# Start-up reordering: first weight loads moved ahead of the index tables, destination-row broadcast and accumulator zeroing moved on the Scalar queue, start-up waits regrouped

A Trainium2 kernel in raw Bass, reviewed for correctness before it was run.

## The reference

~~~python
import numpy as np
import jax
import jax.numpy as jnp
def _softmax(x, axis=-1):
    return jax.nn.softmax(x, axis=axis)
def _gelu(x):
    return jax.nn.gelu(x, approximate=True)
def _silu(x):
    return jax.nn.silu(x)
def _sigmoid(x):
    return jax.nn.sigmoid(x)
def _layernorm(x, axis=-1, eps=1e-05):
    m = jnp.mean(x, axis=axis, keepdims=True)
    v = jnp.var(x, axis=axis, keepdims=True)
    return (x - m) / jnp.sqrt(v + eps)
def _scatter_add(tgt, idx, src, axis=0):
    return tgt.at[idx].add(src)
def _segment_sum(src, seg, n):
    return jax.ops.segment_sum(src, seg, n)
kernel_name = 'mk_gnn_resnorm_d2_gnn_r32_39a6f3'
def setup_inputs(seed: int=0):
    np.random.seed(seed)
    _w = jnp.asarray
    def _rec_inputs():
        import jax
        import jax.numpy as jnp
        _gk = jax.random.key(seed)
        x = -7.329e-05 + 0.9999 * jax.random.normal(jax.random.fold_in(_gk, 1), (10000, 512), jnp.float32)
        _s = jax.random.randint(jax.random.fold_in(_gk, 2), (2500,), 0, 10000, jnp.int32)
        _d = jax.random.randint(jax.random.fold_in(_gk, 3), (2500,), 0, 10000, jnp.int32)
        _loop = jnp.arange(10000, dtype=jnp.int32)
        src = jnp.concatenate([_s, _d, _loop])
        dst = jnp.concatenate([_d, _s, _loop])
        _o = jnp.argsort(dst, stable=True)
        src = src[_o]
        dst = dst[_o]
        return (x, src, dst)
    x, src, dst = _rec_inputs()
    def _L0_gnn_setup():
        import jax, jax.numpy as jnp
        import numpy as np
        N_NODES = 3125
        N_EDGES = 25600
        D = 512
        L = 3
        LN_EPS = 1e-05
        key = jax.random.key(seed)
        ks = jax.random.split(key, 8)
        x = jax.random.normal(ks[0], (N_NODES, D), dtype=jnp.float32)
        edge_index = jax.random.randint(ks[1], (2, N_EDGES), 0, N_NODES, dtype=jnp.int32)
        scale = 1.0 / np.sqrt(D)
        W_l = jax.random.normal(ks[2], (L, D, D), dtype=jnp.float32) * scale
        W_r = jax.random.normal(ks[3], (L, D, D), dtype=jnp.float32) * scale
        b = jax.random.normal(ks[4], (L, D), dtype=jnp.float32) * 0.01
        ln_g = jnp.ones((L, D), dtype=jnp.float32)
        ln_b = jnp.zeros((L, D), dtype=jnp.float32)
        return {'x': x, 'edge_index': edge_index, 'W_l': W_l, 'W_r': W_r, 'b': b, 'ln_g': ln_g, 'ln_b': ln_b}
    _L0_gnn_all = _L0_gnn_setup()
    _L0_gnn_in = {k: v for k, v in _L0_gnn_all.items() if k in ('W_l', 'W_r', 'b', 'ln_g', 'ln_b')}
    del _L0_gnn_all
    def _L1_gnn_setup():
        import jax, jax.numpy as jnp
        import numpy as np
        N, E, DM, H, DFF = (625, 20000, 512, 8, 64)
        DK = DM // H
        def _layernorm(x, g, b, eps=1e-05):
            mu = jnp.mean(x, axis=-1, keepdims=True)
            var = jnp.mean(jnp.square(x - mu), axis=-1, keepdims=True)
            return (x - mu) * jax.lax.rsqrt(var + eps) * g + b
        key = jax.random.key(seed)
        ks = jax.random.split(key, 12)
        s = 0.02
        h = jax.random.normal(ks[0], (N, DM), dtype=jnp.float32)
        src = jax.random.randint(ks[1], (E,), 0, N, dtype=jnp.int32)
        dst = jnp.sort(jax.random.randint(ks[2], (E,), 0, N, dtype=jnp.int32))
        return {'h': h, 'src': src, 'dst': dst, 'Wq': jax.random.normal(ks[3], (DM, DM), dtype=jnp.float32) * s, 'Wk': jax.random.normal(ks[4], (DM, DM), dtype=jnp.float32) * s, 'Wv': jax.random.normal(ks[5], (DM, DM), dtype=jnp.float32) * s, 'Wo': jax.random.normal(ks[6], (DM, DM), dtype=jnp.float32) * s, 'ln1_g': jnp.ones((DM,), jnp.float32), 'ln1_b': jnp.zeros((DM,), jnp.float32), 'ln2_g': jnp.ones((DM,), jnp.float32), 'ln2_b': jnp.zeros((DM,), jnp.float32), 'W1': jax.random.normal(ks[7], (DM, DFF), dtype=jnp.float32) * s, 'b1': jnp.zeros((DFF,), jnp.float32), 'W2': jax.random.normal(ks[8], (DFF, DM), dtype=jnp.float32) * s, 'b2': jnp.zeros((DM,), jnp.float32)}
    _L1_gnn_all = _L1_gnn_setup()
    _L1_gnn_in = {k: v for k, v in _L1_gnn_all.items() if k in ('Wq', 'Wk', 'Wv', 'Wo', 'ln1_g', 'ln1_b', 'ln2_g', 'ln2_b', 'W1', 'b1', 'W2', 'b2')}
    del _L1_gnn_all
    return {'x': x, 'src': src, 'dst': dst, 'L0_gnn_W_l': _L0_gnn_in['W_l'], 'L0_gnn_W_r': _L0_gnn_in['W_r'], 'L0_gnn_b': _L0_gnn_in['b'], 'L0_gnn_ln_g': _L0_gnn_in['ln_g'], 'L0_gnn_ln_b': _L0_gnn_in['ln_b'], 'L1_gnn_Wq': _L1_gnn_in['Wq'], 'L1_gnn_Wk': _L1_gnn_in['Wk'], 'L1_gnn_Wv': _L1_gnn_in['Wv'], 'L1_gnn_Wo': _L1_gnn_in['Wo'], 'L1_gnn_ln1_g': _L1_gnn_in['ln1_g'], 'L1_gnn_ln1_b': _L1_gnn_in['ln1_b'], 'L1_gnn_ln2_g': _L1_gnn_in['ln2_g'], 'L1_gnn_ln2_b': _L1_gnn_in['ln2_b'], 'L1_gnn_W1': _L1_gnn_in['W1'], 'L1_gnn_b1': _L1_gnn_in['b1'], 'L1_gnn_W2': _L1_gnn_in['W2'], 'L1_gnn_b2': _L1_gnn_in['b2']}
def reference(x, src, dst, L0_gnn_W_l, L0_gnn_W_r, L0_gnn_b, L0_gnn_ln_g, L0_gnn_ln_b, L1_gnn_Wq, L1_gnn_Wk, L1_gnn_Wv, L1_gnn_Wo, L1_gnn_ln1_g, L1_gnn_ln1_b, L1_gnn_ln2_g, L1_gnn_ln2_b, L1_gnn_W1, L1_gnn_b1, L1_gnn_W2, L1_gnn_b2):
    import jax
    import jax.numpy as jnp
    def _L0_gnn_ref(x, edge_index, W_l, W_r, b, ln_g, ln_b):
        import jax, jax.numpy as jnp
        import numpy as np
        N_NODES = 3125
        N_EDGES = 25600
        D = 512
        L = 3
        LN_EPS = 1e-05
        src = edge_index[0]
        tgt = edge_index[1]
        n = x.shape[0]
        cnt = jax.ops.segment_sum(jnp.ones((src.shape[0],), x.dtype), tgt, num_segments=n)
        inv_cnt = (1.0 / jnp.maximum(cnt, 1.0))[:, None]
        for i in range(W_l.shape[0]):
            x_in = x
            agg = jax.ops.segment_sum(x[src], tgt, num_segments=n) * inv_cnt
            h = agg @ W_l[i].T + x @ W_r[i].T + b[i]
            mu = jnp.mean(h, axis=-1, keepdims=True)
            var = jnp.mean(jnp.square(h - mu), axis=-1, keepdims=True)
            h = (h - mu) * jax.lax.rsqrt(var + LN_EPS) * ln_g[i] + ln_b[i]
            h = jax.nn.relu(h)
            x = h + x_in
        return x
    def _L1_gnn_ref(h, src, dst, Wq, Wk, Wv, Wo, ln1_g, ln1_b, ln2_g, ln2_b, W1, b1, W2, b2):
        import jax, jax.numpy as jnp
        import numpy as np
        N, E, DM, H, DFF = (625, 20000, 512, 8, 64)
        DK = DM // H
        def _layernorm(x, g, b, eps=1e-05):
            mu = jnp.mean(x, axis=-1, keepdims=True)
            var = jnp.mean(jnp.square(x - mu), axis=-1, keepdims=True)
            return (x - mu) * jax.lax.rsqrt(var + eps) * g + b
        n = h.shape[0]
        q = (h @ Wq).reshape(n, H, DK)
        k = (h @ Wk).reshape(n, H, DK)
        v = (h @ Wv).reshape(n, H, DK)
        e = jnp.einsum('ehd,ehd->eh', k[src], q[dst]) / np.sqrt(DK).astype(np.float32)
        m = jax.ops.segment_max(e, dst, num_segments=n)
        ex = jnp.exp(e - m[dst])
        z = jax.ops.segment_sum(ex, dst, num_segments=n)
        attn = ex / z[dst]
        a = jax.ops.segment_sum(attn[:, :, None] * v[src], dst, num_segments=n)
        a = a.reshape(n, DM)
        o = a @ Wo
        x = _layernorm(h + o, ln1_g, ln1_b)
        f = jax.nn.relu(x @ W1 + b1) @ W2 + b2
        return _layernorm(x + f, ln2_g, ln2_b)
    edge_index = jnp.stack([src, dst])
    x = _layernorm(x + _L0_gnn_ref(x, edge_index, L0_gnn_W_l, L0_gnn_W_r, L0_gnn_b, L0_gnn_ln_g, L0_gnn_ln_b), axis=-1)
    x = _layernorm(x + _L1_gnn_ref(x, src, dst, L1_gnn_Wq, L1_gnn_Wk, L1_gnn_Wv, L1_gnn_Wo, L1_gnn_ln1_g, L1_gnn_ln1_b, L1_gnn_ln2_g, L1_gnn_ln2_b, L1_gnn_W1, L1_gnn_b1, L1_gnn_W2, L1_gnn_b2), axis=-1)
    return x
_drawn_inputs = setup_inputs
def setup_inputs(seed=0):
    import zlib
    import numpy as np
    out = dict(_drawn_inputs(seed))
    spreads = {'L0_gnn_ln_g': (1.0, 0.2),
     'L0_gnn_ln_b': (0.0, 0.1),
     'L1_gnn_ln1_g': (1.0, 0.2),
     'L1_gnn_ln1_b': (0.0, 0.1),
     'L1_gnn_ln2_g': (1.0, 0.2),
     'L1_gnn_ln2_b': (0.0, 0.1),
     'L1_gnn_b1': (0.0, 0.8),
     'L1_gnn_b2': (0.0, 0.1)}
    factors = {'L0_gnn_b': 8.0, 'L1_gnn_Wq': 8.0, 'L1_gnn_Wk': 8.0}
    for name, (base, spread) in spreads.items():
        noise = np.random.default_rng([zlib.crc32(name.encode()), seed]).standard_normal(out[name].shape)
        drawn = base * np.exp(spread * noise) if base else spread * noise
        out[name] = jnp.asarray(drawn.astype(out[name].dtype))
    for name, factor in factors.items():
        out[name] = (out[name] * factor).astype(out[name].dtype)
    return out
~~~

## The kernel before

This version passed the check below.

Parts that the change does not touch are left out, as marked.

~~~python
import numpy as np
import concourse.bass as bass
from concourse import mybir
from contextlib import ExitStack
F32 = mybir.dt.float32
F32R = mybir.dt.float32r
I32 = mybir.dt.int32
ALU = mybir.AluOpType
ACT = mybir.ActivationFunctionType
AX = mybir.AxisListType
P = 128
D = 512
KC = D // P
NODES, EDGES = 10000, 15000
LAYERS, HEADS, DFF = 3, 8, 64
DK = D // HEADS
TS, CB = 8, 12
CS = 4
CU = CB // CS
TT = max(-(-NODES // (P * TS)), -(-EDGES // (P * CB)))
TILES, CHUNKS = TT * TS, TT * CB
NP, EP = TILES * P, CHUNKS * P
AW = D + HEADS
SKIP = 1 << 15
EPS = 1e-5
AHEAD0 = 2 * CB + 3
FAR = 1.0e38
def in_turns(eng, units, stages):
    stages = [(stage, lag, rate[0] if rate else 1) for stage, lag, *rate in stages]
    late = max(-(-lag // (units * rate)) for _, lag, rate in stages)
    def turn(i, guard):
        for unit in range(units):
            for j in range(max(rate for _, _, rate in stages)):
                for stage, lag, rate in stages:
                    at, item = divmod(unit * rate + j - lag, units * rate)
                    if j >= rate or (guard and not 0 <= i + at < TT):
                        continue
                    stage(i + at if guard or at else i, item)
# ... lines 39 to 44 left out
def wait(eng, semaphore, count):
    if not isinstance(count, int) or count > 0:
        eng.wait_ge(semaphore, count)
def build(nc, t, out):
    ctx = ExitStack()
    with ctx:
        def sem(name):
            return ctx.enter_context(nc.semaphore(name))
        def ring(name, n):
            return [sem(f"{name}{i}") for i in range(n)]
        def dram(name, shape, dt=F32):
            return nc.dram_tensor(name, shape, dt, kind="Internal").ap()
        xs = dram("xs", [NP, D])
        agg = dram("agg", [NP, AW])
        lrows = dram("lrows", [CHUNKS, AW])
        hs = dram("hs", [NP, D])
        qs = dram("qs", [NP, D])
# ... lines 62 to 66 left out
        def sb(name, shape, dt=F32):
            size = int(np.prod(shape[1:])) * mybir.dt.size(dt)
            top[0] = -(-top[0] // 32) * 32
            tensor = nc.alloc_sbuf_tensor_at(name, shape, dt, offset=top[0])
            top[0] += size
            return tensor
        ident = sb("ident", [P, P])
        dst_bc = sb("dst_bc", [P, EP], I32)
        src_i = sb("src_i", [P, CHUNKS], I32)
        dst_i = sb("dst_i", [P, CHUNKS], I32)
        dst_f = sb("dst_f", [P, CHUNKS])
        nxt_i = sb("nxt_i", [P, CHUNKS], I32)
        same = sb("same", [P, CHUNKS])
        put_i = sb("put_i", [P, CHUNKS], I32)
        get_now = sb("get_now", [P, CB], I32)
        get_now2 = sb("get_now2", [P, CB], I32)
        put_now = sb("put_now", [P, CB], I32)
        inv_n = sb("inv_n", [P, TILES])
        eps = sb("eps", [P, 1])
        ends_i = sb("ends_i", [CHUNKS, 4], I32)
        ends_f = sb("ends_f", [CHUNKS, 4])
        first_bc = sb("first_bc", [CHUNKS, CHUNKS], I32)
        last_bc = sb("last_bc", [CHUNKS, CHUNKS], I32)
        carry_m = sb("carry_m", [CHUNKS, CHUNKS])
        back_m = sb("back_m", [CHUNKS, CHUNKS])
# ... lines 92 to 94 left out
        onesf = sb("onesf", [P, P])
        drow = sb("drow", [CHUNKS, P], I32)
        e_all = sb("e_all", [P, CHUNKS, HEADS])
        shared = top[0]
        G = sb("G", [P, CS, D])
        Ghi = sb("Ghi", [P, CS, D], F32R)
        Glo = sb("Glo", [P, CS, D], F32R)
        E = sb("E", [P, CS, P], F32R)
        O = sb("O", [P, CS, AW])
        lr = sb("lr", [CHUNKS, AW])
        fx = sb("fx", [CHUNKS, AW])
        fy = sb("fy", [CHUNKS, AW])
        edges_end = top[0]
        zx = sb("zx", [P, 4, D])
# ... lines 109 to 120 left out
        alo = sb("alo", [P, 2, D], F32R)
        ain = sb("ain", [P, 4, AW])
        zin = sb("zin", [P, 4, D])
        inv = sb("inv", [P, 2])
# ... lines 125 to 179 left out
        top[0] = shared
        d_a = sb("d_a", [P, 4, AW])
        d_z = sb("d_z", [P, 4, 2, HEADS])
        d_h = sb("d_h", [P, 4, D])
# ... lines 184 to 204 left out
        b1c = sb("b1c", [DFF, 1])
        b1s = sb("b1s", [DFF, 1])
        ln1_b = sb("ln1_b", [P, KC])
        assert top[0] <= weights + 16 * KC * D
        top[0] = weights + 20 * KC * D
        d_o = sb("d_o", [P, 4, D])
        assert top[0] <= weights + 24 * KC * D
        assert d_end <= weights, (d_end, weights)
        top[0] = rows_end
        d_h2 = sb("d_h2", [P, 4, D])
        top[0] = rows_end
        zero = sb("zero", [P, 4, AW])
        assert top[0] <= nc.sbuf_usable_end
        bank = [ctx.enter_context(nc.psum_tensor(f"bank{i}", [P, 512], F32)) for i in range(8)]
        idx_in, tables, zero_set, zeroed, prep = map(sem, ("idx_in", "tables", "zero_set", "zeroed", "prep"))
        src_in, eps_set = sem("src_in"), sem("eps_set")
        pool_go, dve_go = sem("pool_go"), sem("dve_go")
        w_in, w_hi, w_lo = map(sem, ("w_in", "w_hi", "w_lo"))
        r_in = sem("r_in")
        gathered, scattered, lrow_out = ring("gathered", CS), ring("scattered", CS), ring("lrow_out", CS)
        z_in, z_out, zr_in = ring("z_in", 4), ring("z_out", 4), ring("zr_in", 4)
        b_in, z_tp, z_hi, z_lo, z_mm, z_ev, get2_set = map(
            sem, ("b_in", "z_tp", "z_hi", "z_lo", "z_mm", "z_ev", "get2_set"))
        get_set, put_set, hi_done, lo_done, eq_done, summed, out_main, out_extra = map(
            sem, ("get_set", "put_set", "hi_done", "lo_done", "eq_done", "summed", "out_main", "out_extra"))
        lr_in, carried, fix_in, fixed, fix_out = map(sem, ("lr_in", "carried", "fix_in", "fixed", "fix_out"))
        ring8, ring4, store4 = ring("ring8", 8), ring("ring4", 4), ring("store4", 4)
        xr_in = ring("xr_in", 4)
        inv_max, inv_done, an_done, tposed, nhi, nlo, mm_done, h_done = map(
            sem, ("inv_max", "inv_done", "an_done", "tposed", "nhi", "nlo", "mm_done", "h_done"))
        bn, ag, var_d, sd_done, rc, rs_done, nrm, g_mul, g_add, y_done = map(
            sem, ("bn", "ag", "var_d", "sd_done", "rc", "rs_done", "nrm", "g_mul", "g_add", "y_done"))
        h_out, qk_out = ring("h_out", 4), ring("qk_out", 4)
        a_add, q_ev, k_ev = map(sem, ("a_add", "q_ev", "k_ev"))
        kq_in = ring("kq_in", CS)
        v_tp, v_hid, v_lod, v_mm, v_out, b_mul, b_red = map(sem, ("v_tp", "v_hid", "v_lod", "v_mm", "v_out", "b_mul", "b_red"))
        m_step, m_pe, m_act, ends_out, ends_in = map(sem, ("m_step", "m_pe", "m_act", "ends_out", "ends_in"))
        gx_done, ex_split, b2_split, b1_mm, b1_sum = map(sem, ("gx_done", "ex_split", "b2_split", "b1_mm", "b1_sum"))
        h2_in = ring("h2_in", 4)
        f_tp, f_t, f_1, f_r, f_2 = map(sem, ("f_tp", "f_t", "f_1", "f_r", "f_2"))
        s2_done, s3_done, o_done, nrm2, g_mul2, g_add2 = map(
            sem, ("s2_done", "s3_done", "o_done", "nrm2", "g_mul2", "g_add2"))
        ln2 = [sem(f"ln2_{n}") for n in ("bn", "ag", "var", "sd", "rc", "rs")]
        ln3 = [sem(f"ln3_{n}") for n in ("bn", "ag", "var", "sd", "rc", "rs")]
        ln1 = [bn, ag, var_d, sd_done, rc, rs_done]
        def ahead(l):
            return 3 if l else AHEAD0
        A0, D0 = LAYERS * TILES, (LAYERS + 1) * TILES
        XR_D = LAYERS * 2 * TT
        R4_A = LAYERS * 2 * TT * 16
        R4_D = R4_A + 2 * TT * 32
        ST_V, ST_D = LAYERS * 2 * TT, (LAYERS + 1) * 2 * TT
        def rows(i, s):
            return bass.ds((i * TS + s) * P, P)
        block = ctx.enter_context(nc.Block())
        @block.sync
        def _(eng):
            eng.dma_start(src_i[:, :], t["src_cols"]).then_inc(src_in, 16)
            for tile, name in ((dst_i, "dst_cols"), (nxt_i, "next_cols"), (ends_i, "ends"),
                               (drow, "dst_rows")):
                eng.dma_start(tile[:, :], t[name]).then_inc(idx_in, 16)
            eng.dma_start(first_bc[:, :], t["first_row"].broadcast_to([CHUNKS, CHUNKS])).then_inc(idx_in, 16)
            eng.dma_start(last_bc[:, :], t["last_row"].broadcast_to([CHUNKS, CHUNKS])).then_inc(idx_in, 16)
            eng.dma_start(dst_bc[:, :], t["dst_row"].broadcast_to([P, EP])).then_inc(idx_in, 16)
            def save_last_row(a, i, s):
                g = (a * TT + i) * CB + s
                eng.wait_ge(out_main, g + 1)
                eng.wait_ge(out_extra, g + 1)
                eng.dma_start(lrows[bass.ds(i * CB + s, 1), :], O[P - 1:P, s % CS, :]).then_inc(lrow_out[s % CS], 16)
            def carries(a):
                for s in range(CS):
                    eng.wait_ge(lrow_out[s], 16 * CU * TT * (a + 1))
                eng.dma_start(lr[:, :], lrows).then_inc(lr_in, 16)
                eng.wait_ge(fix_out, 16 * (a + 1))
            second = [t["L0_WrT"][l] for l in range(LAYERS)] + [t["L1_gnn_Wk"]]
            first = [t["L0_WlT"][l] for l in range(LAYERS)] + [t["L1_gnn_Wq"]]
            def load_weights(half, source):
                eng.dma_start(wraw[:, half], source.rearrange("(k p) n -> p k n", p=P)).then_inc(w_in, 16)
            load_weights(1, second[0])
            load_weights(0, first[0])
            for l in range(LAYERS):
                x_now = t["x"] if l == 0 else xs
                eng.dma_start(rows_bc[:, 0], t["L0_gnn_b"][l:l + 1, :].broadcast_to([P, D])).then_inc(b_in, 16)
                wait(eng, y_done, l * TILES)
                for k, name in ((1, "L0_gnn_ln_g"), (2, "L0_gnn_ln_b")):
                    eng.dma_start(rows_bc[:, k], t[name][l:l + 1, :].broadcast_to([P, D])).then_inc(r_in, 16)
                eng.wait_ge(w_lo, 2 * l + 1)
                load_weights(1, second[l + 1])
                def z_load(i, s):
                    g = (l * TT + i) * TS + s
                    wait(eng, z_tp, g - 3)
                    if l:
                        eng.wait_ge(store4[s % 4], 16 * (2 * ((l - 1) * TT + i) + s // 4 + 1))
                    eng.dma_start(zx[:, s % 4, :], x_now[rows(i, s), :]).then_inc(z_in[s % 4], 16)
                def z_store(i, s):
                    eng.wait_ge(z_ev, (l * TT + i) * TS + s + 1)
# ... lines 301 to 307 left out
                def load(i, s):
                    g = (l * TT + i) * TS + s
                    wait(eng, an_done, g - 3)
                    eng.dma_start(ain[:, s % 4, :], agg[rows(i, s), :]).then_inc(ring4[s % 4], 16)
                def store(i, s):
                    g = (l * TT + i) * TS + s
# ... lines 314 to 352 left out
            eng.dma_start(m_ends[:, :, :, :].rearrange("p c a h -> p (c a h)"),
                          ends_m.rearrange("c w -> (c w)").unsqueeze(0).broadcast_to([CHUNKS, 2 * CHUNKS * HEADS])
                          ).then_inc(ends_in, 16)
            for k, name in enumerate(("L1_gnn_ln1_g", "L1_gnn_ln1_b", "L1_gnn_ln2_g", "L1_gnn_ln2_b", "L1_gnn_b2")):
                eng.dma_start(rows_bc[:, k], t[name].broadcast_to([P, D])).then_inc(r_in, 16)
            in_turns(eng, CB, [(lambda i, s: save_last_row(3, i, s), 0)])
            carries(3)
# ... lines 360 to 363 left out
            def d_load(i, s):
                g = i * TS + s
                wait(eng, an_done, A0 + g - 3)
                eng.dma_start(d_a[:, s % 4, :], agg[rows(i, s), :]).then_inc(ring4[s % 4], 16)
            def d_load_h(i, s):
                wait(eng, h_done, A0 + i * TS + s - 3)
# ... lines 370 to 380 left out
        def _(eng):
            last_row = eng.to_reg(NP - 1)
            eng.memset(zero[:, :, :], 0.0).then_inc(zero_set, 1)
            eng.memset(ident[:, :], 0.0).then_inc(prep, 1)
            eng.wait_ge(src_in, 16)
            eng.wait_ge(prep, 1)
            eng.affine_select(out=ident[:, :], in_=ident[:, :], compare_op=ALU.not_equal, fill=1.0,
                              base=0, pattern=[[-1, P]], channel_multiplier=1).then_inc(prep, 1)
            eng.memset(onesf[:, :], 1.0).then_inc(prep, 1)
            eng.wait_ge(tables, 7)
            eng.affine_select(out=carry_m[:, :], in_=carry_m[:, :], compare_op=ALU.is_gt, fill=0.0,
                              base=0, pattern=[[1, CHUNKS]], channel_multiplier=-1).then_inc(prep, 1)
            eng.affine_select(out=back_m[:, :], in_=back_m[:, :], compare_op=ALU.is_gt, fill=0.0,
                              base=0, pattern=[[-1, CHUNKS]], channel_multiplier=1).then_inc(prep, 1)
            def aggregate(a, source):
                def gather(i, s):
# ... lines 397 to 400 left out
                    if s % CS == 0:
                        eng.tensor_copy(get_now[:, s:s + CS], src_i[:, bass.ds(i * CB + s, CS)]).then_inc(get_set, 1)
                        eng.wait_ge(get_set, n * CU + s // CS + 1)
                    eng.sem_inc(pool_go, 1)
# ... lines 405 to 408 left out
                def scatter(i, s):
                    g = (a * TT + i) * CB + s
                    if a == 0 and isinstance(i, int) and i + s == 0:
                        eng.wait_ge(zeroed, 16 * (TILES // CS))
                    if s % CS == 0:
                        for k in range(CS):
# ... lines 415 to 420 left out
                    eng.indirect_dma_start(
                        out=agg, out_offset=bass.IndirectOffsetOnAxis(ap=put_now[:, s:s + 1], axis=0),
                        in_=O[:, s % CS, :], in_offset=None, bounds_check=last_row, oob_is_err=False,
                    ).then_inc(scattered[s % CS], 16)
                in_turns(eng, CB, [(gather, 0), (scatter, CS)])
                for s in range(CS):
                    eng.wait_ge(scattered[s], 16 * CU * TT * (a + 1))
                eng.indirect_dma_start(
                    out=fx[:, :], out_offset=None, in_=agg,
                    in_offset=bass.IndirectOffsetOnAxis(ap=ends_i[:, 0:1], axis=0)).then_inc(fix_in, 16)
                eng.wait_ge(fixed, 2 * (a + 1))
                eng.indirect_dma_start(
                    out=agg, out_offset=bass.IndirectOffsetOnAxis(ap=fix_i[:, 0:1], axis=0),
                    in_=fy[:, :], in_offset=None, bounds_check=last_row, oob_is_err=False).then_inc(fix_out, 16)
                eng.wait_ge(fix_out, 16 * (a + 1))
            for l in range(LAYERS):
# ... lines 437 to 457 left out
            def gather_kq(i, s):
                g = i * CB + s
                wait(eng, b_mul, g - 3)
                if s % CS == 0:
                    eng.tensor_copy(get_now[:, s:s + CS], src_i[:, bass.ds(g, CS)]).then_inc(get_set, 1)
                    eng.tensor_copy(get_now2[:, s:s + CS], dst_i[:, bass.ds(g, CS)]).then_inc(get2_set, 1)
                    eng.wait_ge(get_set, (LAYERS * TT + i) * CU + s // CS + 1)
                    eng.wait_ge(get2_set, i * CU + s // CS + 1)
                eng.sem_inc(pool_go, 1)
                for tile, row, source in ((b_k, get_now, ks), (b_q, get_now2, qs)):
                    eng.indirect_dma_start(
                        out=tile[:, s % CS, :], out_offset=None, in_=source,
                        in_offset=bass.IndirectOffsetOnAxis(ap=row[:, s:s + 1], axis=0)).then_inc(kq_in[s % CS], 16)
            in_turns(eng, CB, [(gather_kq, 0)])
# ... lines 472 to 476 left out
            def attention(i, s):
                g = i * TS + s
                eng.wait_ge(inv_done, TILES + g + 1)
                wait(eng, tposed, D0 + g - 1)
                eng.tensor_tensor(d_n[:, s % 2, :].rearrange("p (h d) -> p h d", h=HEADS),
                                  d_a[:, s % 4, 0:D].rearrange("p (h d) -> p h d", h=HEADS),
                                  d_z[:, s % 4, 1, :].unsqueeze(2).broadcast_to([P, HEADS, DK]),
                                  ALU.mult).then_inc(an_done, 1)
            def gain1(i, s):
                eng.wait_ge(nrm, D0 + i * TS + s + 1)
                eng.tensor_tensor(d_y[:, s, :], d_y[:, s, :], rows_bc[:, 0, :], ALU.mult).then_inc(g_mul, 1)
            def gain2(i, s):
                eng.wait_ge(nrm2, i * TS + s + 1)
                eng.tensor_tensor(d_n2[:, s % 4, :], d_n2[:, s % 4, :], rows_bc[:, 2, :], ALU.mult).then_inc(g_mul2, 1)
            def offset2(i, s):
                eng.wait_ge(g_mul2, i * TS + s + 1)
                eng.tensor_tensor(d_n2[:, s % 4, :], d_n2[:, s % 4, :], rows_bc[:, 3, :], ALU.add).then_inc(g_add2, 1)
            in_turns(eng, TS, [(gain1, 7), (gain2, 15), (attention, 1), (offset2, 15)])
        @block.tensor
        def _(eng):
            eng.wait_ge(prep, 5)
            def segment_sums(a, i, s):
                g = (a * TT + i) * CB + s
                o = s % 2
                eng.wait_ge(eq_done, g + 1)
                eng.wait_ge(hi_done, g + 1)
                wait(eng, out_main, g - 1)
                eng.matmul(bank[o][:, 0:D], E[:, s % CS, :], Ghi[:, s % CS, :], start=True, stop=False)
                eng.wait_ge(lo_done, g + 1)
                eng.matmul(bank[o][:, 0:D], E[:, s % CS, :], Glo[:, s % CS, :], start=False, stop=True)
                wait(eng, out_extra, g - 1)
                if a < 3:
                    last = eng.matmul(bank[2 + o][:, 0:HEADS], E[:, s % CS, :], ones_r[:, 0:HEADS], start=True, stop=True)
                else:
                    c = bass.ds(i * CB + s, 1)
                    eng.matmul(bank[2 + o][:, 0:HEADS], E[:, s % CS, :], ex_hi[:, c, :].rearrange("p c h -> p (c h)"), start=True, stop=False)
                    last = eng.matmul(bank[2 + o][:, 0:HEADS], E[:, s % CS, :], ex_lo[:, c, :].rearrange("p c h -> p (c h)"), start=False, stop=True)
                last.then_inc(summed, 1)
            def carry(a):
                eng.wait_ge(out_main, CHUNKS * (a + 1))
                eng.wait_ge(out_extra, CHUNKS * (a + 1))
                eng.wait_ge(lr_in, 16 * (a + 1))
                eng.matmul(bank[0][0:CHUNKS, 0:D], carry_m[:, :], lr[:, 0:D], start=True, stop=True).then_inc(carried, 1)
                eng.matmul(bank[2][0:CHUNKS, 0:HEADS], carry_m[:, :], lr[:, D:AW], start=True, stop=True).then_inc(carried, 1)
                eng.wait_ge(fixed, 2 * (a + 1))
            def transpose4(into, tile):
                for k in range(KC):
                    last = eng.transpose(into[:, k * P:(k + 1) * P], tile[:, k * P:(k + 1) * P], ident[:, :])
                return last
            def product3(into, terms):
                step, steps = 0, len(terms) * KC * 3
                for hi, lo, w in terms:
                    for k in range(KC):
                        b = slice(k * P, (k + 1) * P)
                        for left, right in ((hi, whi), (hi, wlo), (lo, whi)):
# ... lines 532 to 581 left out
            eng.wait_ge(w_lo, 2 * LAYERS + 3)
            eng.wait_ge(k_ev, TILES)
            eng.wait_ge(q_ev, TILES)
            def v_transposes(i, s):
                g = i * TS + s
# ... lines 587 to 634 left out
                    last = eng.matmul(bank[5][0:DFF, 0:P], w1[:, k, :], d_yt[:, s % 2, k * P:(k + 1) * P],
                                      start=k == 0, stop=k == KC - 1)
                last.then_inc(f_1, 1)
            def f_second(i, s):
                g = i * TS + s
                wait(eng, s2_done, g - 1)
                eng.matmul(bank[6 + s % 2][:, :], ones_r[0:1, :], b2_hi[:, :], start=True, stop=False)
                eng.matmul(bank[6 + s % 2][:, :], ones_r[0:1, :], b2_lo[:, :], start=False, stop=False)
                eng.wait_ge(f_r, g + 1)
                eng.matmul(bank[6 + s % 2][:, :], d_f[:, s % 2, :], w2[:, :], start=False, stop=True).then_inc(f_2, 1)
            eng.wait_ge(b2_split, 3)
            eng.wait_ge(b1_sum, 1)
            in_turns(eng, TS, [(f_second, 12), (d_transposes, 2), (d_products, 4), (f_first, 10), (f_transposes, 8)])
        @block.scalar
        def _(eng):
            eng.wait_ge(zero_set, 1)
            agg_flat = agg.rearrange("(p r) w -> p (r w)", p=P)
            for r in range(TILES // CS):
                eng.dma_start(agg_flat[:, r * CS * AW:(r + 1) * CS * AW],
                              zero[:, :, :].rearrange("p s w -> p (s w)")).then_inc(zeroed, 16)
            eng.wait_ge(eps_set, 1)
            def split_hi(a, i, s):
                g = (a * TT + i) * CB + s
                if a == 3:
                    eng.wait_ge(gx_done, i * CB + s + 1)
                else:
                    eng.wait_ge(gathered[s % CS], 16 * ((a * TT + i) * CU + s // CS + 1))
                wait(eng, summed, g - 3)
                eng.activation(Ghi[:, s % CS, :], (Gx if a == 3 else G)[:, s % CS, :], ACT.Copy).then_inc(hi_done, 1)
            def take_sums(a, i, s):
                g = (a * TT + i) * CB + s
                eng.wait_ge(summed, g + 1)
                wait(eng, scattered[s % CS], 16 * ((a * TT + i) * CU + s // CS))
                wait(eng, lrow_out[s % CS], 16 * ((a * TT + i) * CU + s // CS))
                eng.activation(O[:, s % CS, 0:D], bank[s % 2][:, 0:D], ACT.Copy).then_inc(out_main, 1)
            def deviation(i, s, sems, base, sd_t, mv_t, n):
                eng.wait_ge(sems[1], base + i * TS + s + 1)
                eng.activation(sd_t[:, n, 0:1], mv_t[:, n, 1:2], ACT.Sqrt, bias=eps[:, 0:1]).then_inc(sems[3], 1)
            for l in range(LAYERS):
                if l == 0:
                    eng.wait_ge(w_in, 32)
                    eng.activation(whi[:, 1], wraw[:, 1], ACT.Copy).then_inc(w_hi, 1)
                def z_split(i, s):
                    g = (l * TT + i) * TS + s
                    eng.wait_ge(z_tp, g + 1)
                    wait(eng, z_mm, g - 1)
                    eng.activation(zhi[:, s % 2, :], bank[4 + s % 2][:, :], ACT.Copy).then_inc(z_hi, 1)
                in_turns(eng, 4, [(lambda i, s: split_hi(l, i, s), ahead(l), 3), (z_split, 1, 2),
                                  (lambda i, s: take_sums(l, i, s), 2 + ahead(l), 3)])
                eng.wait_ge(w_in, 16 * (2 * l + 3))
                eng.activation(whi[:, 0], wraw[:, 0], ACT.Copy).then_inc(w_hi, 1)
                eng.wait_ge(z_mm, TILES * (l + 1))
                eng.activation(whi[:, 1], wraw[:, 1], ACT.Copy).then_inc(w_hi, 1)
                def mean(i, s):
                    g = (l * TT + i) * TS + s
                    if l == 0:
                        eng.wait_ge(inv_done, g + 1)
                    eng.wait_ge(ring4[s % 4], 16 * (2 * (l * TT + i) + s // 4 + 1))
# ... lines 693 to 707 left out
                in_turns(eng, TS, [(split_nodes, 3), (mean, 1), (normalise, 6),
                                   (lambda i, s: deviation(i, s, ln1, l * TILES, sd, mv, s % 2), 5)])
            eng.wait_ge(w_in, 16 * (2 * LAYERS + 2))
            eng.wait_ge(mm_done, A0)
# ... lines 712 to 783 left out
                eng.wait_ge(ln3[5], g + 1)
                wait(eng, store4[s % 4], 16 * (ST_D + 2 * i + s // 4))
                eng.activation(d_o[:, s % 4, :], d_s3[:, s % 2, :], ACT.Identity, bias=d_sd[:, 4 + s % 2, 2:3],
                               scale=d_sd[:, 4 + s % 2, 1:2]).then_inc(o_done, 1)
            eng.wait_ge(b2_split, 1)
            eng.activation(b2_hi[:, :], rows_bc[0:1, 4, :], ACT.Copy).then_inc(b2_split, 1)
            eng.wait_ge(b1_sum, 1)
            in_turns(eng, TS, [
                (f_take, 9), (f_relu, 11), (d_split, 3), (d_norm1, 6), (d_norm2, 14), (d_norm3, 17),
                (lambda i, s: deviation(i, s, ln1, D0, d_sd, d_mv, s % 2), 5),
                (lambda i, s: deviation(i, s, ln2, 0, d_sd, d_mv, 2 + s % 2), 13),
                (lambda i, s: deviation(i, s, ln3, 0, d_sd, d_mv, 4 + s % 2), 16)])
        @block.vector
        def _(eng):
            eng.memset(eps[:, :], EPS).then_inc(eps_set, 1)
            eng.wait_ge(idx_in, 16 * 7)
            eng.tensor_copy(dst_f[:, :], dst_i[:, :]).then_inc(tables, 1)
            eng.tensor_tensor(same[:, :], dst_i[:, :], nxt_i[:, :], ALU.is_equal).then_inc(tables, 1)
            eng.tensor_copy(ends_f[:, :], ends_i[:, :]).then_inc(tables, 1)
            eng.wait_ge(tables, 3)
            eng.scalar_tensor_tensor(out=put_i[:, :], in0=same[:, :], scalar=float(SKIP), in1=dst_f[:, :],
                                     op0=ALU.mult, op1=ALU.add).then_inc(tables, 1)
            eng.tensor_tensor(fixt[:, 0:1], ends_f[:, 0:1], ends_f[:, 2:3], ALU.is_equal).then_inc(m_step, 1)
            eng.tensor_tensor(fixt[:, 1:2], ends_f[:, 0:1], ends_f[:, 3:4], ALU.is_equal).then_inc(m_step, 1)
            eng.wait_ge(m_step, 2)
            eng.scalar_tensor_tensor(out=fixt[:, 1:2], in0=fixt[:, 1:2], scalar=-1.0, in1=fixt[:, 0:1],
                                     op0=ALU.add, op1=ALU.mult).then_inc(m_step, 1)
            eng.wait_ge(m_step, 3)
            eng.tensor_scalar(fixt[:, 0:1], fixt[:, 1:2], float(SKIP), float(SKIP), ALU.mult, ALU.add).then_inc(m_step, 1)
            eng.wait_ge(m_step, 4)
            eng.tensor_tensor(fix_i[:, :], fixt[:, 0:1], ends_f[:, 0:1], ALU.add).then_inc(tables, 1)
            eng.tensor_scalar(carry_m[:, :], first_bc[:, :], ends_f[:, 1:2], None, ALU.is_equal).then_inc(tables, 1)
            eng.tensor_scalar(back_m[:, :], last_bc[:, :], ends_f[:, 0:1], None, ALU.is_equal).then_inc(tables, 1)
            eng.wait_ge(prep, 3)
            eng.tensor_copy(ones_r[:, :], onesf[:, :]).then_inc(m_step, 1)
            def weights_lo(n, halves, source=None):
                for k, w in enumerate(halves):
                    eng.wait_ge(w_hi, n + k + 1)
                    eng.tensor_tensor(wlo[:, w], wraw[:, w if source is None else source], whi[:, w].bitcast(F32), ALU.subtract).then_inc(w_lo, 1)
            def equal_edges(a, i, s):
                g = (a * TT + i) * CB + s
                c = i * CB + s
                wait(eng, summed, g - 3)
                eng.tensor_scalar(E[:, s % CS, :], dst_bc[:, bass.ds(c * P, P)], dst_f[:, bass.ds(c, 1)], None,
                                  ALU.is_equal).then_inc(eq_done, 1)
            def weigh(i, s):
                c = i * CB + s
                eng.wait_ge(gathered[s % CS], 16 * ((3 * TT + i) * CU + s // CS + 1))
                wait(eng, lo_done, 3 * CHUNKS + c - 3)
                eng.tensor_tensor(Gx[:, s % CS, :].rearrange("p (h d) -> p h d", h=HEADS),
                                  G[:, s % CS, :].rearrange("p (h d) -> p h d", h=HEADS),
                                  ex[:, bass.ds(c, 1), :].rearrange("p c h -> p (c h)").unsqueeze(2).broadcast_to([P, HEADS, DK]),
                                  ALU.mult).then_inc(gx_done, 1)
            def split_lo(a, i, s):
                g = (a * TT + i) * CB + s
                eng.wait_ge(hi_done, g + 1)
                eng.tensor_tensor(Glo[:, s % CS, :], (Gx if a == 3 else G)[:, s % CS, :], Ghi[:, s % CS, :].bitcast(F32),
                                  ALU.subtract).then_inc(lo_done, 1)
            def take_extra(a, i, s):
# ... lines 843 to 845 left out
                wait(eng, lrow_out[s % CS], 16 * ((a * TT + i) * CU + s // CS))
                eng.tensor_copy(O[:, s % CS, D:AW], bank[2 + s % 2][:, 0:HEADS]).then_inc(out_extra, 1)
            def fix(a):
                eng.wait_ge(fix_in, 16 * (a + 1))
                eng.wait_ge(carried, 2 * (a + 1))
                eng.tensor_tensor(fy[:, 0:D], fx[:, 0:D], bank[0][0:CHUNKS, 0:D], ALU.add).then_inc(fixed, 1)
                eng.tensor_tensor(fy[:, D:AW], fx[:, D:AW], bank[2][0:CHUNKS, 0:HEADS], ALU.add).then_inc(fixed, 1)
            def norm_steps(base, sems, tile, st_t, mv_t, sd_t):
                def moments(i, s):
                    eng.bn_stats(st_t(s), tile(s)).then_inc(sems[0], 1)
                def mean_variance(i, s):
                    eng.wait_ge(sems[0], base + i * TS + s + 1)
# ... lines 858 to 866 left out
            for l in range(LAYERS):
# ... lines 868 to 905 left out
                moments, mean_variance, invert, shift = norm_steps(
                    l * TILES, ln1, lambda s: h[:, s % 2, :], lambda s: st[:, s % 2, :],
                    lambda s: mv[:, s % 2, :], lambda s: sd[:, s % 2, :])
                def moments_of_sum(i, s):
# ... lines 910 to 949 left out
            in_turns(eng, 4, [(score, 0, 3), (v_split_lo, 1, 2)])
            eng.wait_ge(v_mm, TILES)
            eng.memset(m_row[:, :, :], 0.0).then_inc(m_step, 1)
            eng.wait_ge(m_step, 6)
            eng.tensor_tensor(m_row[:, 0, 1:P], drow[:, 1:P], drow[:, 0:P - 1], ALU.is_equal)
            eng.tensor_tensor(m_row[:, 1, 0:P - 1], drow[:, 1:P], drow[:, 0:P - 1], ALU.is_equal).then_inc(m_step, 1)
            eng.wait_ge(m_step, 7)
            for k, tile in enumerate((m_new, m_end)):
                eng.tensor_scalar(tile[:, :, :], m_row[:, k:k + 1, :].broadcast_to([CHUNKS, HEADS, P]), -1.0, FAR, ALU.add, ALU.mult)
            for k, tile in enumerate((m_first, m_last)):
                eng.tensor_scalar(m_t[:, k, :], drow[:, :], ends_f[:, k:k + 1], None, ALU.is_equal).then_inc(m_step, 1)
                eng.wait_ge(m_step, 8 + k)
                eng.tensor_scalar(tile[:, :], m_t[:, k, :], -1.0, FAR, ALU.add, ALU.mult)
            eng.tensor_scalar(m_prev[:, :], back_m[:, :], -1.0, FAR, ALU.add, ALU.mult)
            eng.tensor_scalar(m_next[:, :], carry_m[:, :], -1.0, FAR, ALU.add, ALU.mult).then_inc(m_step, 1)
# ... lines 965 to 976 left out
            for k, mask in enumerate((m_prev, m_next)):
                eng.tensor_tensor(m_ends[:, :, k], m_ends[:, :, k], mask[:, :].unsqueeze(2).broadcast_to([CHUNKS, CHUNKS, HEADS]),
                                  ALU.add).then_inc(m_step, 1)
                eng.wait_ge(m_step, 15 + 2 * k)
                eng.tensor_reduce(m_c[:, k, :], m_ends[:, :, k].rearrange("p c h -> p h c"), AX.X, ALU.max).then_inc(m_step, 1)
            eng.wait_ge(m_step, 18)
            for k, mask in enumerate((m_first, m_last)):
                eng.tensor_tensor(m_t[:, :, :], mask[:, :].unsqueeze(1).broadcast_to([CHUNKS, HEADS, P]),
                                  m_c[:, k, :].unsqueeze(2).broadcast_to([CHUNKS, HEADS, P]), ALU.add).then_inc(m_step, 1)
                eng.wait_ge(m_step, 19 + 2 * k)
                eng.tensor_tensor(m_e[:, :, :], m_e[:, :, :], m_t[:, :, :], ALU.max).then_inc(m_step, 1)
# ... lines 988 to 1004 left out
            def inverse_weight(i, s):
                g = TILES + i * TS + s
                eng.wait_ge(ring4[s % 4], R4_D + 16 * (2 * i + s // 4 + 1))
                eng.tensor_scalar(d_z[:, s % 4, 0, :], d_a[:, s % 4, D:AW], 1e-30, None, ALU.max).then_inc(inv_max, 1)
                eng.wait_ge(inv_max, g + 1)
                eng.reciprocal(d_z[:, s % 4, 1, :], d_z[:, s % 4, 0, :]).then_inc(inv_done, 1)
# ... lines 1011 to 1054 left out
_SAME = ["L0_gnn_b", "L0_gnn_ln_g", "L0_gnn_ln_b", "L1_gnn_Wq", "L1_gnn_Wk", "L1_gnn_Wv", "L1_gnn_Wo",
         "L1_gnn_W1", "L1_gnn_W2"]
_ROWS = ["L1_gnn_ln1_g", "L1_gnn_ln1_b", "L1_gnn_ln2_g", "L1_gnn_ln2_b", "L1_gnn_b2"]
def kernel(**inputs):
# ... lines 1059 to 1062 left out
    x[:NODES] = a["x"]
    src = np.zeros(EP, np.int32)
    src[:EDGES] = a["src"]
    dst = np.full(EP, NODES, np.int32)
    dst[:EDGES] = a["dst"]
    around = np.full(EP + 2, -1, np.int32)
    around[1:-1] = dst
    first = np.arange(CHUNKS) * P
# ... lines 1071 to 1091 left out
    t = {n: nc.dram_tensor("in_" + n, v.shape, mybir.dt.from_np(v.dtype), kind="ExternalInput").ap()
         for n, v in arrays.items()}
    out = nc.dram_tensor("out", (NP, D), F32, kind="ExternalOutput").ap()
# ... lines 1095 to 1098 left out
~~~

## The change

The change shortens the start of the kernel. The first two weight halves are loaded before the index tables. The large `dst_bc` broadcast moves to the Scalar queue under its own semaphore `bc_in`, and the zeroing of `agg` is issued behind the first weight split. The Tensor engine waits only for the identity and the ones (`prep` 3) before it starts, and the wait for the carry masks (`prep` 5) moves into `carry`, where the masks are first used.

~~~diff
--- before.py
+++ after.py
@@ -216,9 +216,9 @@
         zero = sb("zero", [P, 4, AW])
         assert top[0] <= nc.sbuf_usable_end
         bank = [ctx.enter_context(nc.psum_tensor(f"bank{i}", [P, 512], F32)) for i in range(8)]
         idx_in, tables, zero_set, zeroed, prep = map(sem, ("idx_in", "tables", "zero_set", "zeroed", "prep"))
-        src_in, eps_set = sem("src_in"), sem("eps_set")
+        src_in, eps_set, bc_in = sem("src_in"), sem("eps_set"), sem("bc_in")
         pool_go, dve_go = sem("pool_go"), sem("dve_go")
         w_in, w_hi, w_lo = map(sem, ("w_in", "w_hi", "w_lo"))
         r_in = sem("r_in")
         gathered, scattered, lrow_out = ring("gathered", CS), ring("scattered", CS), ring("lrow_out", CS)
@@ -258,15 +258,8 @@
             return bass.ds((i * TS + s) * P, P)
         block = ctx.enter_context(nc.Block())
         @block.sync
         def _(eng):
-            eng.dma_start(src_i[:, :], t["src_cols"]).then_inc(src_in, 16)
-            for tile, name in ((dst_i, "dst_cols"), (nxt_i, "next_cols"), (ends_i, "ends"),
-                               (drow, "dst_rows")):
-                eng.dma_start(tile[:, :], t[name]).then_inc(idx_in, 16)
-            eng.dma_start(first_bc[:, :], t["first_row"].broadcast_to([CHUNKS, CHUNKS])).then_inc(idx_in, 16)
-            eng.dma_start(last_bc[:, :], t["last_row"].broadcast_to([CHUNKS, CHUNKS])).then_inc(idx_in, 16)
-            eng.dma_start(dst_bc[:, :], t["dst_row"].broadcast_to([P, EP])).then_inc(idx_in, 16)
             def save_last_row(a, i, s):
                 g = (a * TT + i) * CB + s
                 eng.wait_ge(out_main, g + 1)
                 eng.wait_ge(out_extra, g + 1)
@@ -281,8 +274,14 @@
             def load_weights(half, source):
                 eng.dma_start(wraw[:, half], source.rearrange("(k p) n -> p k n", p=P)).then_inc(w_in, 16)
             load_weights(1, second[0])
             load_weights(0, first[0])
+            eng.dma_start(src_i[:, :], t["src_cols"]).then_inc(src_in, 16)
+            for tile, name in ((dst_i, "dst_cols"), (nxt_i, "next_cols"), (ends_i, "ends"),
+                               (drow, "dst_rows")):
+                eng.dma_start(tile[:, :], t[name]).then_inc(idx_in, 16)
+            eng.dma_start(first_bc[:, :], t["first_row"].broadcast_to([CHUNKS, CHUNKS])).then_inc(idx_in, 16)
+            eng.dma_start(last_bc[:, :], t["last_row"].broadcast_to([CHUNKS, CHUNKS])).then_inc(idx_in, 16)
             for l in range(LAYERS):
                 x_now = t["x"] if l == 0 else xs
                 eng.dma_start(rows_bc[:, 0], t["L0_gnn_b"][l:l + 1, :].broadcast_to([P, D])).then_inc(b_in, 16)
                 wait(eng, y_done, l * TILES)
@@ -493,9 +492,9 @@
                 eng.tensor_tensor(d_n2[:, s % 4, :], d_n2[:, s % 4, :], rows_bc[:, 3, :], ALU.add).then_inc(g_add2, 1)
             in_turns(eng, TS, [(gain1, 7), (gain2, 15), (attention, 1), (offset2, 15)])
         @block.tensor
         def _(eng):
-            eng.wait_ge(prep, 5)
+            eng.wait_ge(prep, 3)
             def segment_sums(a, i, s):
                 g = (a * TT + i) * CB + s
                 o = s % 2
                 eng.wait_ge(eq_done, g + 1)
@@ -512,8 +511,9 @@
                     eng.matmul(bank[2 + o][:, 0:HEADS], E[:, s % CS, :], ex_hi[:, c, :].rearrange("p c h -> p (c h)"), start=True, stop=False)
                     last = eng.matmul(bank[2 + o][:, 0:HEADS], E[:, s % CS, :], ex_lo[:, c, :].rearrange("p c h -> p (c h)"), start=False, stop=True)
                 last.then_inc(summed, 1)
             def carry(a):
+                eng.wait_ge(prep, 5)
                 eng.wait_ge(out_main, CHUNKS * (a + 1))
                 eng.wait_ge(out_extra, CHUNKS * (a + 1))
                 eng.wait_ge(lr_in, 16 * (a + 1))
                 eng.matmul(bank[0][0:CHUNKS, 0:D], carry_m[:, :], lr[:, 0:D], start=True, stop=True).then_inc(carried, 1)
@@ -646,13 +646,8 @@
             eng.wait_ge(b1_sum, 1)
             in_turns(eng, TS, [(f_second, 12), (d_transposes, 2), (d_products, 4), (f_first, 10), (f_transposes, 8)])
         @block.scalar
         def _(eng):
-            eng.wait_ge(zero_set, 1)
-            agg_flat = agg.rearrange("(p r) w -> p (r w)", p=P)
-            for r in range(TILES // CS):
-                eng.dma_start(agg_flat[:, r * CS * AW:(r + 1) * CS * AW],
-                              zero[:, :, :].rearrange("p s w -> p (s w)")).then_inc(zeroed, 16)
             eng.wait_ge(eps_set, 1)
             def split_hi(a, i, s):
                 g = (a * TT + i) * CB + s
                 if a == 3:
@@ -673,8 +668,14 @@
             for l in range(LAYERS):
                 if l == 0:
                     eng.wait_ge(w_in, 32)
                     eng.activation(whi[:, 1], wraw[:, 1], ACT.Copy).then_inc(w_hi, 1)
+                    eng.dma_start(dst_bc[:, :], t["dst_row"].broadcast_to([P, EP])).then_inc(bc_in, 16)
+                eng.wait_ge(zero_set, 1)
+                agg_flat = agg.rearrange("(p r) w -> p (r w)", p=P)
+                for r in range(TILES // CS):
+                    eng.dma_start(agg_flat[:, r * CS * AW:(r + 1) * CS * AW],
+                                  zero[:, :, :].rearrange("p s w -> p (s w)")).then_inc(zeroed, 16)
                 def z_split(i, s):
                     g = (l * TT + i) * TS + s
                     eng.wait_ge(z_tp, g + 1)
                     wait(eng, z_mm, g - 1)
@@ -795,9 +796,9 @@
                 (lambda i, s: deviation(i, s, ln3, 0, d_sd, d_mv, 4 + s % 2), 16)])
         @block.vector
         def _(eng):
             eng.memset(eps[:, :], EPS).then_inc(eps_set, 1)
-            eng.wait_ge(idx_in, 16 * 7)
+            eng.wait_ge(idx_in, 16 * 6)
             eng.tensor_copy(dst_f[:, :], dst_i[:, :]).then_inc(tables, 1)
             eng.tensor_tensor(same[:, :], dst_i[:, :], nxt_i[:, :], ALU.is_equal).then_inc(tables, 1)
             eng.tensor_copy(ends_f[:, :], ends_i[:, :]).then_inc(tables, 1)
             eng.wait_ge(tables, 3)
@@ -822,8 +823,10 @@
                     eng.tensor_tensor(wlo[:, w], wraw[:, w if source is None else source], whi[:, w].bitcast(F32), ALU.subtract).then_inc(w_lo, 1)
             def equal_edges(a, i, s):
                 g = (a * TT + i) * CB + s
                 c = i * CB + s
+                if a == 0 and isinstance(i, int) and i + s == 0:
+                    eng.wait_ge(bc_in, 16)
                 wait(eng, summed, g - 3)
                 eng.tensor_scalar(E[:, s % CS, :], dst_bc[:, bass.ds(c * P, P)], dst_f[:, bass.ds(c, 1)], None,
                                   ALU.is_equal).then_inc(eq_done, 1)
             def weigh(i, s):
~~~

## The check

The check is the build for the chip, then a run in the instruction-level simulator with its race detector on. The run must end, and the outputs must be finite and agree with the reference within bounds. The ways it can end:

A. it passes
B. a data race: two accesses to the same memory (SBUF, PSUM or DRAM) that nothing orders, a PSUM bank conflict among them
C. a semaphore race: a wait that different increments can meet, or an increment or clear that is not ordered with a wait and can change what the wait sees
D. deadlock or hang: instructions wait on each other for ever, whether the build finds the cycle, the simulator stops, or the run times out
E. NaN or inf turns up in an output or on the way
F. wrong values: finite, but they differ from the reference by more than the check allows
G. a read of memory that was never written or still holds another tile's data, or an access out of bounds
H. the build refuses the kernel: no space, an operand or instruction that the hardware rules do not allow, or a check of the builder such as low-precision accumulation
I. the chip stops the program with an error

## The review, before the run

Sizes used below: TT = 10, TILES = 80, CHUNKS = 120, NP = 10240 and AW = 520.

**Zeroing of `agg` (highest risk).** The block `eng.wait_ge(zero_set, 1)` … `.then_inc(zeroed, 16)` used to stand before the layer loop. It now stands inside `for l in range(LAYERS)`, at the level of `if l == 0:` and not under it. The Scalar engine therefore issues 20 DMAs in each of three layers, and `zeroed` ends at 960 instead of 320.

The only wait shown on it is in Pool's `scatter`: `if a == 0 and isinstance(i, int) and i + s == 0: eng.wait_ge(zeroed, 16 * (TILES // CS))`, which is 320. Layer 0 is ordered by that line. For a = 1 and a = 2 no wait exists.

Are the zeroing DMAs of l = 1 ordered with earlier uses of `agg`? Yes. Scalar's `mean` waits on `ring4` for every tile of layer 0, so all layer 0 loads have landed, and they came after the carry fix.

Are they ordered with later uses? No.
- A scatter of a = 1 waits for `O`, which `take_sums` fills after Scalar has issued the zeroing. Issue order on Scalar says nothing of a DMA's completion; the Trainium skill's DMA page states that only the full semaphore increment shows that the data landed.
- Pool's indirect write to `agg` and the zeroing write are therefore unordered writes to the same DRAM rows.
- Sync's direct `load` of `agg[rows(i, s), :]` in layer 1 is unordered with them as well, so the conflict does not depend on how indirect writes are tracked.

The window is real. Each DMA moves 128 × 8320 B, about 1.06 MB, so 20 of them move 21 MB, some 50 µs or more. With `ahead(1) == 3`, the first scatters come only a few chunks into the layer. DMA r covers rows p·80 + 4r to p·80 + 4r + 3, so rows 0–79 are spread over all 20 DMAs, and the first scatters hit exactly those rows. Without a detector, finished sums could be replaced by zeros.

The source has the same weakness. `zero` shares `rows_end` with `d_h2`, and nothing waits for the last 40 zeroing DMAs before `d_h2` is loaded.

**`zeroed` as a semaphore.** The wait for 320 cannot be met by layer 1 increments, because Scalar reaches l = 1 only after the layer 0 scatters behind that wait. That wait is no semaphore race.

**`dst_bc`.** Scalar's DMA writes it and Vector's `equal_edges` reads it after `eng.wait_ge(bc_in, 16)`. The guard needs chunk (0, 0) to arrive with an integer `i`. With any lag, that chunk falls in the guarded opening turns; lag 27 at 12 per turn puts it in turn 2, counted from 0. Later reads follow on the same engine. Safe.

**`idx_in`.** Four tables plus `first_bc` and `last_bc` make 6 × 16 = 96, matching `eng.wait_ge(idx_in, 16 * 6)`. Safe.

**`prep`.** The order is the `ident` memset, the `ident` select, `onesf`, `carry_m`, `back_m`. Value 3 covers `ident`, and Vector already relied on the same value. `carry` waits for 5 before reading `carry_m`. Vector's later reads of `carry_m` and `back_m` follow `v_mm`, which Tensor raises after `carry` in the layers. Safe.

**`w_in`.** The first two loads still give 32, and later loads wait on `w_lo` as before. Safe.

**Deadlock.** Sync's moved DMAs wait on nothing. Pool needs `src_in` and `tables`, Vector needs `idx_in`, and Scalar needs `w_in`, `eps_set` and `zero_set`. No cycle appears.

**Shapes, PSUM and numerics.** No tile, bank or arithmetic changed. Repeated zeroing would be harmless if it were ordered, since every real node has a self loop and is rewritten in each pass.

The place that deserves the least trust is the zeroing loop at l = 1 against the scatters and loads of aggregate 1.

Chances: A 4%, B 88%, C 2%, D 1%, E 1%, F 3%, G 0.5%, H 0.3%, I 0.2%.

Forecast: B

## The result

The version failed with a data race.

~~~text
RaceCondition: Single-core race (core 0)
WRITE(agg) without proper synchronization with prior op WRITE(agg) that updates zeroed to 336, but this WRITE only waited on zeroed >= 320. Both are SDMA packets (numbered per (queue, engine) ring, over the whole run, in the order their producers registered them): prior is packets on HWDGE queue of Activation (qActDynamicHW) engines 0,1,2,3,4,5,6,7,8,9,10,11,12,13,14,15 (#21 on engine 0); current is packet #247 on SWDGE queue 0 (qPoolDynamic) engine 0: different DMA queues, and nothing but a waited semaphore orders packets across queues. Remedy: wait the earlier DMA's semaphore before issuing  [cut]
Prior Instruction I-16637 : ACT DMACopy wait:S[zero_set]>=1 out=[dt.float32@agg_set:[[41600, 128], [1, 2080]]] in=[dt.float32@zero_163_set:[[2080, 128], [1, 2080]]] queue=qActDynamicHW mode=Copy oob_is_err=True cce_op=AluOpType.bypass single_packet=False ant_dge_precooked=True  update:S[zeroed]+=16
Current Instruction I-5478 :  PL DMACopy out=[dt.float32@agg_set:[[520, 10240], [1, 520]]] in=[dt.float32@O_78_set:[[2080, 128], [1, 520]], dt.int32@put_now_59_set:[[12, 128], [1, 1]], R[Pool_val_10239_4855]] queue=qPoolDynamic mode=Copy oob_is_err=False cce_op=AluOpType.bypass single_packet=False ant_dge_precooked=False  update:S[scattered0]+=16
~~~

## The repair

A later version passed the same check. Against the failing version:

~~~diff
--- before.py
+++ after.py
@@ -664,23 +664,23 @@
                 eng.activation(O[:, s % CS, 0:D], bank[s % 2][:, 0:D], ACT.Copy).then_inc(out_main, 1)
             def deviation(i, s, sems, base, sd_t, mv_t, n):
                 eng.wait_ge(sems[1], base + i * TS + s + 1)
                 eng.activation(sd_t[:, n, 0:1], mv_t[:, n, 1:2], ACT.Sqrt, bias=eps[:, 0:1]).then_inc(sems[3], 1)
             for l in range(LAYERS):
                 if l == 0:
                     eng.wait_ge(w_in, 32)
                     eng.activation(whi[:, 1], wraw[:, 1], ACT.Copy).then_inc(w_hi, 1)
                     eng.dma_start(dst_bc[:, :], t["dst_row"].broadcast_to([P, EP])).then_inc(bc_in, 16)
-                eng.wait_ge(zero_set, 1)
-                agg_flat = agg.rearrange("(p r) w -> p (r w)", p=P)
-                for r in range(TILES // CS):
-                    eng.dma_start(agg_flat[:, r * CS * AW:(r + 1) * CS * AW],
-                                  zero[:, :, :].rearrange("p s w -> p (s w)")).then_inc(zeroed, 16)
+                    eng.wait_ge(zero_set, 1)
+                    agg_flat = agg.rearrange("(p r) w -> p (r w)", p=P)
+                    for r in range(TILES // CS):
+                        eng.dma_start(agg_flat[:, r * CS * AW:(r + 1) * CS * AW],
+                                      zero[:, :, :].rearrange("p s w -> p (s w)")).then_inc(zeroed, 16)
                 def z_split(i, s):
                     g = (l * TT + i) * TS + s
                     eng.wait_ge(z_tp, g + 1)
                     wait(eng, z_mm, g - 1)
                     eng.activation(zhi[:, s % 2, :], bank[4 + s % 2][:, :], ACT.Copy).then_inc(z_hi, 1)
                 in_turns(eng, 4, [(lambda i, s: split_hi(l, i, s), ahead(l), 3), (z_split, 1, 2),
                                   (lambda i, s: take_sums(l, i, s), 2 + ahead(l), 3)])
                 eng.wait_ge(w_in, 16 * (2 * l + 3))
                 eng.activation(whi[:, 0], wraw[:, 0], ACT.Copy).then_inc(w_hi, 1)
~~~

## Why

**The fault.** The zeroing block on the Scalar queue moved from before the layer loop to inside `for l in range(LAYERS):`. It landed at the level of `if l == 0:`, not under it. The lines are `eng.wait_ge(zero_set, 1)`, the `agg_flat` view, and the loop that ends in `.then_inc(zeroed, 16)`.

Before the change the block ran once: TILES // CS = 80 // 4 = 20 DMAs, so `zeroed` ended at 20 × 16 = 320. After it, the block runs for l = 0, 1 and 2, and `zeroed` would end at 960.

The only wait on `zeroed` in the lines printed is in `scatter`, under `if a == 0 and isinstance(i, int) and i + s == 0:`, and its count is `16 * (TILES // CS)` = 320. It was written for one zeroing pass.

**How the message arises.** The layer 0 pass takes `zeroed` to 320, and Pool waits for that once before its first scatter. At l = 1 Scalar passes `eng.wait_ge(zero_set, 1)` at once, since `zero_set` already stands at 1, and issues the zeroing again. The first of these DMAs (r = 0) takes the semaphore to 320 + 16 = 336, the value in the message.

Its printed output pattern, `[[41600, 128], [1, 2080]]`, fits that loop. One partition's share is 80 rows × 520 = 41600 elements, and one DMA covers 4 × 520 = 2080 of them.

The current instruction is a Pool indirect write of `O` into `agg`, the `scatter`. Pool's knowledge of `zeroed` is still "only waited on zeroed >= 320". The two writes sit on `qActDynamicHW` and `qPoolDynamic`, and the message says that only a waited semaphore orders packets across queues. No such wait exists, so the detector stops the run.

A path through `O` does not help. `take_sums` runs on Scalar after the zeroing has been issued, but issuing a DMA is not its completion.

**The repair.** The whole repair indents these five lines into `if l == 0:`. The l = 1 and l = 2 zeroing DMAs no longer exist, `zeroed` ends at 320 again, and the single wait in `scatter` covers every increment. This cures the fault and does not merely silence the check, because the unordered writes are gone. The later version passed. That run, like the version before the change, also shows that one zeroing pass is enough for the results.

Everything else the change did is left as it was: the weight loads ahead of the tables, `bc_in`, `idx_in` at 96, and `prep` split into 3 and 5. The passing run shows no fault in any of it.

Another route, a wait for 320 × (a + 1) before the first scatter of each layer, is not run. It would keep 40 zeroing DMAs that the kernel does not need.

**Not settled.** The message does not name the chunk or trip of the scatter. The checker prints the indirect write's target as all of `agg`, so it does not show which rows met. It shows no conflict with Sync's reads of `agg`, nor one over the SBUF space that `zero` shares with `d_h2`. The run stopped at the first race, so values were never compared.

## On a chip

It would be a real hazard on a chip: a late zeroing write can land on a row that a layer 1 or layer 2 scatter has already filled, and that row's sums would then be zeros. The Trainium skill's page on DMA supports this, since it says that the ordering a kernel author has between DMAs is the completion semaphore, and that placing both on the same queue or engine is not a substitute. How often the zeroing would lose is not run.

## The review in hindsight

The review forecast B and named the pair of accesses that the tool reported. The step that decided it was reading the indentation, "at the level of `if l == 0:` and not under it", and then counting: 20 DMAs per layer against a wait for 320 that only `a == 0` takes. Closing the path through `O` by separating issue from completion removed an apparent order.

One step was stated more firmly than the printed code allows. That the layer 0 loads "came after the carry fix" rests on the order of Sync's calls, and those lines are left out of the printed code. The forecast did not depend on it.

The further conflicts it named, Sync's layer 1 loads and the overlap of `zero` with `d_h2`, are not shown by the run, which stopped at the write against write. The 50 µs window is an estimate and was not measured.

## What to carry to other kernels

When a one-time set-up block moves next to a loop, check which level of indentation it landed on, and multiply its semaphore increments by the trips it now takes. Then find every wait on that semaphore and see whether it still covers the last increment; a wait guarded for the first pass orders only the first pass. A DMA issued earlier on some engine is not a DMA that has landed, so a chain of compute semaphores from the issuing engine, with no wait on the DMA's own semaphore, does not order its data against a write on another queue.
